# A change to a kernel

A Trainium2 kernel in raw Bass. Each change is traced through the code before it is run; then its result is given, and at the end why.

## The inputs

The reference program's inputs, by name, type and shape:

~~~text
x: float32 [3125, 128]
src: int32 [53125]
dst: int32 [53125]
edge_attr_128: float32 [53125, 128]
edge_weight1: float32 [53125, 1]
L0_gnn_W0: float32 [128, 256]
L0_gnn_as0: float32 [4, 64]
L0_gnn_ad0: float32 [4, 64]
L0_gnn_b0: float32 [256]
L0_gnn_W1: float32 [256, 256]
L0_gnn_as1: float32 [4, 64]
L0_gnn_ad1: float32 [4, 64]
L0_gnn_b1: float32 [256]
L0_gnn_W2: float32 [256, 128]
L0_gnn_as2: float32 [1, 128]
L0_gnn_ad2: float32 [1, 128]
L0_gnn_b2: float32 [128]
L1_gnn_W0: float32 [128, 128]
L1_gnn_att_src0: float32 [4, 32]
L1_gnn_att_dst0: float32 [4, 32]
L1_gnn_b0: float32 [128]
L1_gnn_W1: float32 [128, 128]
L1_gnn_att_src1: float32 [4, 32]
L1_gnn_att_dst1: float32 [4, 32]
L1_gnn_b1: float32 [128]
L2_gnn_gamma: float32 [128]
L2_gnn_beta: float32 [128]
L2_gnn_Wt: float32 [256, 128]
L2_gnn_bt: float32 [128]
L2_gnn_Wq: float32 [128, 128]
L2_gnn_bq: float32 [128]
L2_gnn_Wk: float32 [128, 128]
L2_gnn_bk: float32 [128]
L2_gnn_Wv: float32 [128, 128]
L2_gnn_bv: float32 [128]
L3_gnn_W1: float32 [128, 128]
L3_gnn_b1: float32 [128]
L3_gnn_W2: float32 [128, 128]
L3_gnn_b2: float32 [128]
~~~

## The kernel

This version passes the check below. Parts that the changes do not touch are left out, as marked.

~~~python
import concourse.bass as bass
from concourse import mybir
from contextlib import ExitStack
import math
f32 = mybir.dt.float32
bf16 = mybir.dt.bfloat16
i32 = mybir.dt.int32
u32 = mybir.dt.uint32
ALU = mybir.AluOpType
ACT = mybir.ActivationFunctionType
AX = mybir.AxisListType
ds = bass.ds
N = 3125
E = 53125
P = 128
NB = -(-N // P)
LASTN = N - (NB - 1) * P
D = 128
# ... lines 19 to 25 left out
NT = T0[NCH]
RM = 4 * KM
RW_REC = 132
NEG = -float(2 ** 100)
FAR = 9999.0
SLOPE = 0.2
EPS_SM = 1e-16
# ... lines 33 to 38 stand in the diff
    shape = list(a.shape)
    shape[axis] = n
    return a.to_broadcast(shape)
def rows(ap1d):
    return ap1d.partition_broadcast(P)
class Sig:
    def __init__(self, handle):
        self.h = handle
        self.base = 0
        self.total = 0
    def stage(self, n):
        self.base = self.total
        self.total += n
    def at(self, i):
        return self.base + i + 1
def gnn(nc, T, out):
    ctx = ExitStack()
    sb = lambda n, s, d=f32: ctx.enter_context(nc.sbuf_tensor(n, s, d))
    sem = lambda n: ctx.enter_context(nc.semaphore(n))
    sig = lambda n: Sig(sem(n))
    with ctx:
        ident = sb("ident", [P, P])
# ... lines 61 to 63 left out
        ones = sb("ones", [P, P])
# ... lines 65 to 71 left out
        WA = sb("WA", [P, 2, 264])
        brow = sb("brow", [P, 4, 256])
        minus = sb("minus", [P, 1])
        bank = [ctx.enter_context(nc.psum_tensor(f"bank{i}", [P, 512], f32)) for i in range(8)]
        v_step, a_step, s_load = sem("vector_step"), sem("act_step"), sem("s_load")
        count = {"v": 0, "a": 0, "load": 0}
        def link(v, ins):
            count["v"] += 1
            ins.then_inc(v_step, 1)
            v.wait_ge(v_step, count["v"])
# ... lines 82 to 85 left out
        def load(eng, dst, src):
            count["load"] += 16
            eng.dma_start(dst, src).then_inc(s_load, 16)
        def loaded(eng):
            eng.wait_ge(s_load, count["load"])
        rec_d = nc.dram_tensor("sorted_edges", [P * NT, RW_REC], f32).ap()
        rec_v = rec_d.rearrange("(p t) f -> p t f", p=P)
        def setup():
            with ExitStack() as c2:
                sb2 = lambda n, s, d=f32: c2.enter_context(nc.sbuf_tensor(n, s, d))
# ... lines 96 to 109 left out
                base = sb2("base", [P, NB])
# ... lines 111 to 143 left out
                with nc.Block() as block:
# ... lines 145 to 169 left out
                    def _(g):
# ... lines 171 to 180 left out
                        own(g.affine_select(out=ident[:, :], in_=ident[:, :], compare_op=ALU.not_equal, fill=1.0,
                                            base=0, pattern=[[-1, P]], channel_multiplier=1))
# ... lines 183 to 192 left out
                        own(g.affine_select(out=tri[:, :], in_=ones[:, :], compare_op=ALU.is_gt, fill=0.0,
                                            base=0, pattern=[[1, P]], channel_multiplier=-1))
# ... lines 195 to 197 left out
                        own(g.affine_select(out=later[:, :], in_=later[:, :], compare_op=ALU.is_ge, fill=0.0,
                                            base=0, pattern=[[1, P]], channel_multiplier=-1))
# ... lines 200 to 224 left out
                    def _(v):
# ... lines 226 to 265 left out
                        def place(k):
# ... lines 267 to 379 left out
                    def _(a):
                        for k, (c0, n) in enumerate(HG):
                            a.wait_ge(s_hist, c0 + n)
                            a.activation(CNT[:, :, c0:c0 + n], psH[k % 2][:, 0:n * NB].rearrange("p (c h) -> p h c", h=NB),
                                         ACT.Copy).then_inc(s_cnt, 1)
                        for q in range(NG4):
# ... lines 386 to 388 left out
                            a.activation(evT[q % 2][:, :, :], psE[q % 2][:, :].rearrange("p (c e) -> p c e", e=P), ACT.Copy).then_inc(s_evc, 1)
# ... lines 390 to 393 left out
                            a.activation(rec[k % 3][:, 4 * i:4 * i + 4, 0:D], psW[q % 2][:, :].rearrange("p (c e) -> p c e", e=P),
                                         ACT.Copy).then_inc(s_rec, 1)
        setup()
        X = sb("X", [P, NB, D])
        Z = sb("Z", [P, NB, 264])
        acc = sb("acc", [P, NB, 264])
        ring = sb("ring", [P, 3 * KM, 264])
        ring_flat = ring[:, :, :].rearrange("p t c -> p (t c)")
        Y = ring_flat[:, 0:NB * 256].rearrange("p (b c) -> p b c", c=256)
        free = [NB * 256 + NB * (D + 1)]
        def carve(*shape):
            n = math.prod(shape)
            part = ring_flat[:, free[0]:free[0] + n]
# ... lines 407 to 420 stand in the diff
        Vp = sb("Vp", [P, NB, 12], bf16)
        own_z = sb("own_z", [P, NB, 4])
        F = sb("F", [RM, NCH, P + 2], bf16)
        FA = sb("FA", [RM, NCH, P], bf16)
        FB = sb("FB", [RM, NCH, P], bf16)
        cmF = sb("cmF", [1, NT])
# ... lines 427 to 441 left out
        dl = sb("dl", [1, 4])
        fac = sb("fac", [1, 8])
        oh1 = sb("oh1", [1, P])
        dFr, dLr, eqr, sgr = sb("dFr", [1, KM]), sb("dLr", [1, KM + 1]), sb("eqr", [1, KM]), sb("sgr", [1, KM])
        at = [sb(f"at{i}", [P, KM]) for i in range(2)]
        zE = sb("zE", [P, KM])
# ... lines 448 to 507 stand in the diff
            halves[0] += 2
            mark = halves[0]
            with nc.Block() as block:
                @block.vector
                def _(v):
                    before(v)
                    v.nop().then_inc(s_half, 1)
                    if after:
                        v.wait_ge(s_half, mark)
                        after(v)
                @block.scalar
                def _(a):
                    a.wait_ge(s_half, mark - 1)
                    act_step(a).then_inc(s_half, 1)
        z_in, scans, ends, steps, back, backs, w_done, p_done, fac_done, pt_done, put_done, scale_in, scaled = (sig(n) for n in (
# ... lines 523 to 531 left out
        gathered = [sem(f"gathered{i}") for i in range(4)]
        landed = [0, 0, 0, 0]
        meta_in = [sem(f"meta_in{i}") for i in range(4)]
        odt_in = [sem(f"odt_in{i}") for i in range(2)]
        odt_marks = [0, 0]
        odt_out = [sem(f"odt_stored{i}") for i in range(2)]
        ev_in = [sem(f"ev_in{i}") for i in range(4)]
# ... lines 539 to 560 left out
        def block_values(eng, t0, n):
            values = []
# ... lines 563 to 568 left out
        class BlockValues:
            def __init__(self, eng):
                self.eng, self.kept = eng, {}
# ... lines 572 to 579 left out
        class Softmax:
            def __init__(self, Hn, own, slope):
                self.Hn, self.own, self.slope = Hn, own, slope
            def scan_steps(self, v, c):
                K, R = SIZES[c], self.Hn * SIZES[c]
# ... lines 585 to 678 left out
            def rescale(self, v, c, b, C):
# ... lines 680 to 683 left out
                a4 = acc[:, ds(b, 1), 0:RW].rearrange("p a (h c) -> p (a h) c", h=Hn)
# ... lines 685 to 688 left out
        def gat_edges(table, C, Hn, own, build, following=None):
            W1 = C + 1
            RW = Hn * W1
# ... lines 692 to 710 left out
            def share(c, q, n):
# ... lines 712 to 718 left out
            with nc.Block() as block:
# ... lines 720 to 755 left out
                def _(v):
# ... lines 757 to 762 left out
                    def masks(c):
# ... lines 764 to 772 left out
                        first, last = psF[:, 0:K], psF[:, 32:32 + K + 1]
# ... lines 774 to 930 left out
                def _(a):
# ... lines 932 to 944 left out
                    def keep_dst_terms(c):
                        K, R = SIZES[c], Hn * SIZES[c]
# ... lines 947 to 951 left out
                    def keep_src_terms(c):
                        K, R = SIZES[c], Hn * SIZES[c]
# ... lines 954 to 957 left out
                    def put(c):
                        K, R = SIZES[c], Hn * SIZES[c]
# ... lines 960 to 1010 left out
        def edge_attention(table, following):
# ... lines 1012 to 1026 left out
            def share(c, q, n):
# ... lines 1028 to 1030 left out
            with nc.Block() as block:
# ... lines 1032 to 1042 left out
                def _(g):
                    for c in range(NCH):
                        for i in range(SIZES[c]):
                            if c >= 2 and i % 4 == 0:
                                g.wait_ge(sum_done.h, sum_done.at(T0[c - 2] // 4 + min(i, SIZES[c - 2] - 1) // 4))
                            g.indirect_dma_start(
                                out=G2[:, gslot(c, i), :], out_offset=None, in_=table,
                                in_offset=bass.IndirectOffsetOnAxis(ap=meta[:, T0[c] + i, 0:1], axis=0)).then_inc(gathered[c % 2], 16)
                @block.vector
                def _(v):
# ... lines 1053 to 1071 left out
                    def attn(c):
                        K = SIZES[c]
# ... lines 1074 to 1096 left out
                    values = BlockValues(v)
# ... lines 1098 to 1127 left out
                def _(pe):
# ... lines 1129 to 1140 left out
                    def logits(c):
                        K = SIZES[c]
# ... lines 1143 to 1154 left out
                    values = BlockValues(pe)
# ... lines 1156 to 1178 left out
                def _(a):
# ... lines 1180 to 1184 left out
                    def put(c):
                        K = SIZES[c]
# ... lines 1187 to 1197 left out
        def edge_sums(table, following):
# ... lines 1199 to 1204 left out
            with nc.Block() as block:
                @block.sync
                def _(sp):
                    following.load(sp)
# ... lines 1209 to 1218 left out
                def _(v):
# ... lines 1220 to 1226 left out
                    values = BlockValues(v)
# ... lines 1228 to 1254 left out
        def loads_of(pairs):
            with nc.Block() as block:
                @block.sync
                def _(sp):
                    for dst, src in pairs:
                        load(sp, dst, src)
                    loaded(sp)
        def vector_part(program):
            with nc.Block() as block:
# ... lines 1264 to 1275 stand in the diff
            r = small[:, 0, 0:NB * Hn].rearrange("p (b h) -> p b h", h=Hn)
# ... lines 1277 to 1300 stand in the diff
            if following:
                prep_count[0] += 16 * following.loads
            return prep_count[0]
        bias_row = brow[:, :, :].rearrange("p r c -> p (r c)")[:, 256:520]
        class GatWeights:
            def __init__(self, name, K, W, a_s, a_d, b, C, Hn, shift):
                self.name, self.kt, self.W, self.a_s, self.a_d, self.b = name, K // P, W, a_s, a_d, b
                self.C, self.Hn, self.shift = C, Hn, shift
                self.HC, self.RW = Hn * C, Hn * (C + 1)
                self.cols = self.RW + Hn
                self.loads = 2 + self.kt + (0 if shift is None else 1)
            def load(self, sp):
                HC = self.HC
                sp.dma_start(brow[:, 1, 0:HC], rows(self.a_s.rearrange("h c -> (h c)"))).then_inc(s_prep, 16)
                sp.dma_start(brow[:, 2, 0:HC], rows(self.a_d.rearrange("h c -> (h c)"))).then_inc(s_prep, 16)
                for k in range(self.kt):
                    sp.dma_start(self.raw(k), self.W[k * P:(k + 1) * P, :]).then_inc(s_prep, 16)
                if self.shift is not None:
                    sp.dma_start(brow[:, 0, 0:HC], rows(self.b)).then_inc(s_prep, 16)
            def raw(self, k):
                return (brow[:, 3, 0:self.HC], wrow[:, 0:self.HC])[k]
            def prepare(self, v):
                HC, RW, Hn, C = self.HC, self.RW, self.Hn, self.C
                hc = lambda ap: ap.rearrange("p (h c) -> p h c", h=Hn)
                tmp = small[:, :, :].rearrange("p r c -> p (r c)")[:, 0:HC]
                for k in range(self.kt):
# ... lines 1327 to 1329 left out
                    link(v, v.reduce_sum(own[:, :, C], hc(tmp), AX.X))
                    link(v, v.tensor_tensor(tmp, self.raw(k), brow[:, 2, 0:HC], ALU.mult))
                    link(v, v.reduce_sum(WA[:, k, RW:RW + Hn], hc(tmp), AX.X))
                if self.shift is not None:
                    link(v, v.memset(bias_row, 0.0))
                    link(v, v.tensor_scalar(bias_row[:, 0:RW].rearrange("p (h c) -> p h c", h=Hn)[:, :, 0:C], hc(brow[:, 0, 0:HC]),
                                            self.shift, None, ALU.add))
# ... lines 1337 to 1343 stand in the diff
        class Projection:
            def __init__(self, src, K, W, cols, func=ACT.Copy):
                self.src, self.kt, self.W, self.cols, self.func = src, K // P, W, cols, func
                for x in (turned, kept, made, stored):
                    x.stage(NB)
            def turn(self, pe, b):
                if b >= 4:
                    pe.wait_ge(kept.h, kept.at(b - 4))
                for k in range(self.kt):
                    ins = pe.transpose(bank[b % 4][:, k * P:(k + 1) * P], self.src[:, b, k * P:(k + 1) * P], ident[:, :])
                ins.then_inc(turned.h, 1)
            def keep(self, a, b):
                a.wait_ge(turned.h, turned.at(b))
                if b >= 4:
                    a.wait_ge(made.h, made.at(b - 4))
                a.activation(xTs[b % 4][:, 0:self.kt, :], bank[b % 4][:, 0:self.kt * P].rearrange("p (k e) -> p k e", e=P),
                             self.func).then_inc(kept.h, 1)
            def multiply(self, pe, b):
                pe.wait_ge(kept.h, kept.at(b))
                if b >= 4:
                    pe.wait_ge(stored.h, stored.at(b - 4))
                for k in range(self.kt):
                    ins = pe.matmul(bank[4 + b % 4][:, 0:self.cols], xTs[b % 4][:, k, :], self.W[:, k, 0:self.cols],
                                    start=(k == 0), stop=(k == self.kt - 1))
                ins.then_inc(made.h, 1)
            def store(self, v, b, bias=None):
                v.wait_ge(made.h, made.at(b))
                x = bank[4 + b % 4][:, 0:self.cols]
                if bias is None:
                    ins = v.tensor_scalar(Z[:, b, 0:self.cols], x, 0.0, None, ALU.add)
                else:
                    ins = v.tensor_tensor(Z[:, b, 0:self.cols], x, bias, ALU.add)
                ins.then_inc(stored.h, 1)
            def multiply_all(self, pe, ready):
                for b in range(NB + 2):
                    if b < NB:
                        if ready and b % GB5 == 0:
                            pe.wait_ge(rows_ready.h, rows_ready.at(b // GB5))
# ... lines 1382 to 1393 left out
        def split_terms(v, w, own_edge):
            C, Hn, RW = w.C, w.Hn, w.RW
# ... lines 1396 to 1408 left out
        def table_of(w):
            return nc.dram_tensor(f"table_{w.name}", [NB * P, w.RW], f32).ap()
        def first_table(w):
            loads_before(w)
            table = table_of(w)
            pr = Projection(X, D, WA, w.cols)
            with nc.Block() as block:
                @block.sync
                def _(sp):
                    w.load(sp)
                    send_table(sp, table, w.RW)
                @block.vector
                def _(v):
                    v.wait_ge(s_prep, prep_count[0])
                    w.prepare(v)
                    v.nop().then_inc(rows_ready.h, 1)
                    for b in range(NB):
                        pr.store(v, b, bias_row[:, 0:w.cols])
                    split_terms(v, w, True)
                @block.tensor
                def _(pe):
                    rows_ready.stage(1)
                    pe.wait_ge(rows_ready.h, rows_ready.at(0))
                    pr.multiply_all(pe, False)
                @block.scalar
                def _(a):
                    for b in range(NB):
                        pr.keep(a, b)
# ... lines 1437 to 1447 stand in the diff
            f1, f2, top = view(0), view(1), view(2)
            den = head_rows(acc, C, Hn)[:, :, :, C]
            mx, zo = acc[:, :, RW:RW + Hn], own_z[:, :, 0:Hn]
            def before(v):
                link(v, v.tensor_scalar(top, den, 0.0, NEG, ALU.is_equal, ALU.mult))
                link(v, v.tensor_tensor(f1, mx, top, ALU.add))
                link(v, v.tensor_tensor(top, f1, zo, ALU.max))
                link(v, v.tensor_tensor(f1, f1, top, ALU.subtract))
                link(v, v.tensor_tensor(f2, zo, top, ALU.subtract))
            both = small[:, 0:2, 0:NB * Hn]
            def after(v):
                link(v, v.tensor_tensor(top, den, f1, ALU.mult))
                link(v, v.scalar_tensor_tensor(top, top, EPS_SM, f2, ALU.add, ALU.add))
                link(v, v.reciprocal(top, top))
                link(v, v.tensor_tensor(f1, f1, top, ALU.mult))
                link(v, v.tensor_tensor(f2, f2, top, ALU.mult))
# ... lines 1464 to 1466 left out
        def elu_table(w):
            f1, f2 = own_factors(64, 4)
            a4, z4 = head_rows(acc, 64, 4), head_rows(Z, 64, 4)
# ... lines 1470 to 1472 left out
            table = table_of(w)
# ... lines 1474 to 1476 left out
                def _(sp):
                    send_table(sp, table, w.RW)
# ... lines 1479 to 1502 left out
                def _(pe):
                    pr.multiply_all(pe, True)
# ... lines 1505 to 1521 left out
        def relu_table(w, prev_C, prev_H):
            a4 = head_rows(acc, prev_C, prev_H)
            rows_ready.stage(NG5)
            table = table_of(w)
            pr = Projection(Yl, D, WA, w.cols, ACT.Relu)
            with nc.Block() as block:
                @block.sync
                def _(sp):
                    send_table(sp, table, w.RW)
                @block.vector
                def _(v):
                    r = denominators(v, a4[:, :, :, prev_C], prev_H)
                    def average(g):
                        b = part5(g)
                        y = Yl[:, b, :]
                        link(v, v.tensor_tensor(y.rearrange("p b (h c) -> p b h c", h=prev_H), a4[:, b, :, 0:prev_C],
                                                bc(r[:, b, :], 3, prev_C), ALU.mult))
                        v.tensor_tensor(y, y, bc(brow[:, 0, 0:D], 1, GB5), ALU.add).then_inc(rows_ready.h, 1)
# ... lines 1540 to 1547 left out
                def _(pe):
                    pr.multiply_all(pe, True)
                @block.scalar
                def _(a):
                    for g in range(NG5):
                        for b in range(g * GB5, (g + 1) * GB5):
                            pr.keep(a, b)
                        clear_acc(a, g)
            return table
        def plain_table(w, src):
            table = table_of(w)
# ... lines 1559 to 1561 left out
                def _(sp):
                    send_table(sp, table, w.RW)
                @block.vector
                def _(v):
                    for b in range(NB):
                        pr.store(v, b)
                    split_terms(v, w, False)
                @block.tensor
                def _(pe):
                    pr.multiply_all(pe, False)
                @block.scalar
                def _(a):
                    for b in range(NB):
                        pr.keep(a, b)
                    for g in range(NG5):
                        clear_acc(a, g)
            return table
        class Loads:
            def __init__(self, *pairs):
                self.pairs, self.loads = pairs, len(pairs)
            def load(self, sp):
                for dst, src in self.pairs:
                    sp.dma_start(dst, src).then_inc(s_prep, 16)
            def prepare(self, v):
                pass
        def centred(v, g):
            x = X[:, part5(g), :]
            mean, var = small[:, 1, part5(g)], small[:, 2, part5(g)]
# ... lines 1590 to 1596 left out
        s_var, s_root = sig("variance_ready"), sig("root_ready")
        def norm_table(w):
# ... lines 1599 to 1603 left out
            table = table_of(w)
            pr = Projection(X, D, WA, w.cols)
            with nc.Block() as block:
                @block.sync
                def _(sp):
                    send_table(sp, table, w.RW)
                @block.vector
                def _(v):
                    def normed(g):
# ... lines 1613 to 1620 left out
                        x, var = centred(v, g)
                        v.tensor_scalar(var, var, EPS_LN, None, ALU.add).then_inc(s_var.h, 1)
                    def scaled(g):
                        x, root = X[:, part5(g), :], small[:, 2, part5(g)]
                        v.wait_ge(s_root.h, s_root.at(g))
                        link(v, v.reciprocal(root, root))
                        v.tensor_tensor(x, x, bc(root, 2, D), ALU.mult).then_inc(rows_ready.h, 1)
# ... lines 1628 to 1639 left out
                def _(pe):
                    pr.multiply_all(pe, True)
                @block.scalar
                def _(a):
                    def root(g):
                        x = small[:, 2, part5(g)]
                        a.wait_ge(s_var.h, s_var.at(g))
                        a.activation(x, x, ACT.Sqrt).then_inc(s_root.h, 1)
# ... lines 1648 to 1654 left out
                            root(g + 2)
            return table
        s_raw, s_tw, s_comp, s_wready, s_bias = (sig(n) for n in (
            "raw_weights_turned", "turned_weights_kept", "key_weights_ready", "scaled_weights_ready", "bias_sums_ready"))
        s_part = [sig(f"key_part{i}") for i in range(4)]
        def key_table(prev_C, prev_H):
            a4 = head_rows(acc, prev_C, prev_H)
            rows_ready.stage(NG5)
            for x in (*s_part, s_var, s_root):
                x.stage(NG5)
            for x in (s_raw, s_tw, s_comp, s_wready, s_bias):
                x.stage(2)
            table = nc.dram_tensor("table_l2", [NB * P, D], f32).ap()
            pr = Projection(X, D, WA, 257)
            roots = small[:, 2, 0:2 * NB].rearrange("p (i b) -> p i b", i=2)
            r2 = roots[:, 1, :]
            oz = own_z[:, :, :].rearrange("p b c -> p (b c)")
            gamma, beta, bq, bk = (oz[:, i:i + 1] for i in range(4))
            both = WA[:, 1, 0:257]
            flat = brow[:, :, :].rearrange("p r c -> p (r c)")
            bt, rawq, rawk = flat[:, 256:513], flat[:, 768:896], flat[:, 896:1024]
            QKf = Z[:, :, D:257]
            with nc.Block() as block:
                @block.sync
                def _(sp):
                    send_table(sp, table, D)
                @block.vector
                def _(v):
                    r = denominators(v, a4[:, :, :, prev_C], prev_H)
                    def normed(g):
# ... lines 1685 to 1690 left out
                        x, var = centred(v, g)
# ... lines 1692 to 1696 left out
                        v.tensor_copy(var, raised).then_inc(s_var.h, 1)
                    def scaled(g):
                        x, root = X[:, part5(g), :], roots[:, 0, part5(g)]
                        v.wait_ge(s_root.h, s_root.at(g))
                        link(v, v.reciprocal(root, root))
                        v.tensor_tensor(x, x, bc(root, 2, D), ALU.mult).then_inc(rows_ready.h, 1)
# ... lines 1703 to 1739 left out
                def _(a):
                    a.wait_ge(s_prep, prep_count[0])
# ... lines 1742 to 1744 left out
                    a.wait_ge(s_raw.h, s_raw.at(0))
                    a.activation(keyR[:, D:2 * D], bank[6][:, 0:P], ACT.Copy)
                    a.activation(qT, bank[6][:, P:2 * P], ACT.Copy).then_inc(s_tw.h, 1)
                    a.wait_ge(s_comp.h, s_comp.at(0))
                    a.activation(both[:, D:257], bank[7][:, 0:129], ACT.Copy).then_inc(s_wready.h, 1)
                    a.wait_ge(s_wready.h, s_wready.at(0))
                    a.activation(WA[:, 0, 0:257], both, ACT.Copy, scale=gamma).then_inc(s_wready.h, 1)
                    a.wait_ge(s_bias.h, s_bias.at(0))
                    a.activation(bias2, bank[6][:, 0:257], ACT.Copy).then_inc(s_bias.h, 1)
                    def high(g):
                        a.wait_ge(stored.h, stored.at((g + 1) * GB5 - 1))
                        a.activation(acc[:, part5(g), 0:132], ones[:, 0:1].unsqueeze(1).to_broadcast([P, GB5, 132]), ACT.Copy, scale=0.0)
                        a.activation(QKhi[:, part5(g), :], QKf[:, part5(g), :], ACT.Copy).then_inc(s_part[0].h, 1)
                    def root(g):
                        x = roots[:, :, part5(g)]
                        a.wait_ge(s_var.h, s_var.at(g))
                        a.activation(x, x, ACT.Sqrt).then_inc(s_root.h, 1)
# ... lines 1762 to 1770 left out
                    high(NG5 - 1)
                    for g in range(NG5):
                        a.wait_ge(s_part[1].h, s_part[1].at(g))
                        a.activation(QKmid[:, part5(g), :], QKf[:, part5(g), :], ACT.Copy).then_inc(s_part[2].h, 1)
                    a.wait_ge(s_table, table_count[0])
                    for g in range(NG5):
# ... lines 1777 to 1804 stand in the diff
            loads_of([(X[:, 0:NB - 1, :], x[0:(NB - 1) * P, :].rearrange("(b p) c -> p b c", p=P)),
                      (X[0:LASTN, NB - 1, :], x[(NB - 1) * P:N, :])])
        W0a = GatWeights("l0a", D, T["L0_gnn_W0"], T["L0_gnn_as0"], T["L0_gnn_ad0"], T["L0_gnn_b0"], 64, 4, -1.0)
        W0b = GatWeights("l0b", 256, T["L0_gnn_W1"], T["L0_gnn_as1"], T["L0_gnn_ad1"], T["L0_gnn_b1"], 64, 4, -1.0)
        W0c = GatWeights("l0c", 256, T["L0_gnn_W2"], T["L0_gnn_as2"], T["L0_gnn_ad2"], T["L0_gnn_b2"], 128, 1, 0.0)
        W1a = GatWeights("l1a", D, T["L1_gnn_W0"], T["L1_gnn_att_src0"], T["L1_gnn_att_dst0"], T["L1_gnn_b0"], 32, 4, None)
# ... lines 1811 to 1819 left out
        loads_of([(brow[:, 0, 0:D], rows(T["L1_gnn_b1"]))])
        flat = brow[:, :, :].rearrange("p r c -> p (r c)")
        oz = own_z[:, :, :].rearrange("p b c -> p (b c)")
        column = lambda x: x.rearrange("(a b) -> a b", b=1)
        gat_edges(table1b, 32, 4, False, False, Loads(
            (oz[:, 0:1], column(T["L2_gnn_gamma"])), (oz[:, 1:2], column(T["L2_gnn_beta"])),
# ... lines 1826 to 1865 stand in the diff
    from concourse import mybir as _mybir
    from concourse.bass_utils import run_bass_kernel_spmd as _run
    nc = _bacc.Bacc("TRN2", target_bir_lowering=False, num_devices=1)
    arrays, T = {}, {}
    for name, a in inputs.items():
        a = _np.ascontiguousarray(a)
        arrays[f"in_{name}"] = a
        T[name] = nc.dram_tensor(f"in_{name}", a.shape, _mybir.dt.from_np(a.dtype), kind="ExternalInput").ap()
# ... lines 1874 to 1877 left out
~~~

## The check

Each version is built for the chip and then run in the instruction-level simulator with its race detector on. The run must end, and the outputs must be finite and agree with the reference within bounds. A version can fail by a data race, a semaphore race, a deadlock, NaN or inf, wrong values, a read of memory that it has not written, or a refusal by the build. The simulator fills memory that was never written with NaN and refuses most reads of bytes that still belong to an earlier tile. The race detector takes semaphore waits and drains, with what follows from them, as order. Queue order serves between TensorE's matmuls and transposes, except in the row-tile case below; on another engine it does not order a compute instruction's write after an earlier compute instruction's read, whatever the distance. It also counts as data races, when nothing orders them, two engines on one PSUM bank and 32-partition quadrant, reads included; two matmuls from different row tiles of one tiling mode into one bank and quadrant; and two Pool instructions in which different Q7 cores both read or both write the same 16 partitions, the cores being counted from each operand's start partition. A wait on an engine's compute instruction covers its earlier compute instructions. Most reads of SBUF or PSUM bytes last written under another tensor's name are refused, padding included.

## Change 1, to the kernel above

~~~diff
--- before.py
+++ after.py
@@ -33,6 +33,7 @@
 EPS_LN = 1e-5
 SB = 16
 NBAT = EC // SB
+GB5 = 5
 assert NT * P >= E + NB * (P - 1) and EC % SB == 0 and all(k % 4 == 0 for k in SIZES)
 def bc(ap, axis, n):
     a = ap.unsqueeze(axis)
@@ -407,14 +408,12 @@
             free[0] += n
             names = "abc"[:len(shape)]
             return part.rearrange(f"p ({' '.join(names)}) -> p {' '.join(names)}", **dict(zip(names, shape)))
-        WR, vec, wtmp = carve(2, 256), carve(2, 256), carve(256)
         xTs = [carve(2, P) for i in range(4)]
         scratch = carve(5, D)
         keyR, qT, bias2, turnedW = carve(257), carve(P), carve(257), carve(P)
         QKhi, QKmid = (acc[:, :, 132:264].bitcast(bf16)[:, :, o:o + 129] for o in (0, 130))
         QKlo = Z[:, :, :].bitcast(bf16)[:, :, 0:129]
-        xs = [carve(256) for i in range(2)]
-        xT = [carve(2, P) for i in range(2)]
+        xT5 = [carve(GB5, P) for i in range(2)]
         QKp = Z[:, :, :].rearrange("p b c -> p (b c)").bitcast(bf16)[:, 0:NB * 3 * 129].rearrange("p (b q c) -> p b q c", q=3, c=129)
         small = sb("small", [P, 4, NB * 4])
         wrow = sb("wrow", [P, 256])
@@ -448,60 +447,6 @@
         pE = [sb(f"pE{i}", [P, KM]) for i in range(2)]
         prod = [x[:, :, :].rearrange("p t e -> p (t e)").bitcast(f32)[:, 0:129] for x in Ob]
         odt_d = nc.dram_tensor("dst_onehots", [P, NT, P], bf16).ap()
-        nm_in, nm_tr, nm_ev, nm_mm, nm_out = (sem(n) for n in ("nm_in", "nm_tr", "nm_ev", "nm_mm", "nm_out"))
-        nm_base = [0]
-        def node_matmul(src, K, W, cols, store, bias=None, less=0.0):
-            kt = K // P
-            B = nm_base[0]
-            nm_base[0] += NB
-            psM, psN = bank[0:2], bank[2:4]
-            def w(eng, s, b, back):
-                if b >= back:
-                    eng.wait_ge(s, b + (B + 1 - back))
-            with nc.Block() as block:
-                @block.vector
-                def _(v):
-                    def stage(b, s):
-                        w(v, nm_tr, b, 2)
-                        v.tensor_scalar(xs[s][:, 0:K], src[:, b, :], less, None, ALU.subtract).then_inc(nm_in, 1)
-                    stage(0, 0)
-                    stage(1, 1)
-                    for b in range(NB):
-                        if b + 2 < NB:
-                            stage(b + 2, b % 2)
-                        w(v, nm_mm, b, 0)
-                        store(v, b, psN[b % 2][:, 0:cols], bias).then_inc(nm_out, 1)
-                @block.tensor
-                def _(pe):
-                    def tr(b, s):
-                        w(pe, nm_in, b, 0)
-                        w(pe, nm_ev, b, 2)
-                        for k in range(kt):
-                            ins = pe.transpose(psM[s][:, k * P:(k + 1) * P], xs[s][:, k * P:(k + 1) * P], ident[:, :])
-                        ins.then_inc(nm_tr, 1)
-                    tr(0, 0)
-                    for b in range(NB):
-                        if b + 1 < NB:
-                            tr(b + 1, (b + 1) % 2)
-                        w(pe, nm_ev, b, 0)
-                        w(pe, nm_out, b, 2)
-                        for k in range(kt):
-                            ins = pe.matmul(psN[b % 2][:, 0:cols], xT[b % 2][:, k, :], W[:, k, 0:cols],
-                                            start=(k == 0), stop=(k == kt - 1))
-                        ins.then_inc(nm_mm, 1)
-                @block.scalar
-                def _(a):
-                    for b in range(NB):
-                        w(a, nm_tr, b, 0)
-                        w(a, nm_mm, b, 2)
-                        a.activation(xT[b % 2][:, 0:kt, :], psM[b % 2][:, 0:kt * P].rearrange("p (k e) -> p k e", e=P),
-                                     ACT.Copy).then_inc(nm_ev, 1)
-        def into(dst, cols):
-            def store(v, b, ps, bias):
-                if bias is not None:
-                    return v.tensor_tensor(dst[:, b, 0:cols], ps, bias, ALU.add)
-                return v.tensor_scalar(dst[:, b, 0:cols], ps, 0.0, None, ALU.add)
-            return store
         s_half = sem("s_half")
         halves = [0]
         def vector_act_vector(before, act_step, after):
@@ -1264,12 +1209,6 @@
                 @block.vector
                 def _(v):
                     program(v)
-        def store_table(table, cols):
-            with nc.Block() as block:
-                @block.sync
-                def _(sp):
-                    load(sp, table.rearrange("(b p) c -> p b c", p=P), Z[:, :, 0:cols])
-                    loaded(sp)
         def head_rows(ap, C, Hn):
             return ap[:, :, 0:Hn * (C + 1)].rearrange("p b (h c) -> p b h c", h=Hn)
         def denominators(v, den, Hn):
@@ -1277,24 +1216,6 @@
             link(v, v.tensor_scalar(r, den, EPS_SM, None, ALU.add))
             link(v, v.reciprocal(r, r))
             return r
-        def row(i, cols):
-            return bc(brow[:, i, 0:cols], 1, NB)
-        def layernorm_into(src, dst, tmp, gamma=None, beta=None):
-            mean, var = small[:, 1, 0:NB], small[:, 2, 0:NB]
-            def before(v):
-                link(v, v.reduce_sum(mean, src, AX.X))
-                link(v, v.tensor_scalar(mean, mean, 1.0 / D, None, ALU.mult))
-                link(v, v.tensor_tensor(src, src, bc(mean, 2, D), ALU.subtract))
-                link(v, v.tensor_tensor(tmp, src, src, ALU.mult))
-                link(v, v.reduce_sum(var, tmp, AX.X))
-                link(v, v.tensor_scalar(var, var, 1.0 / D, EPS_LN, ALU.mult, ALU.add))
-            def after(v):
-                link(v, v.reciprocal(var, var))
-                link(v, v.tensor_tensor(dst, src, bc(var, 2, D), ALU.mult))
-                if gamma is not None:
-                    link(v, v.tensor_tensor(dst, dst, gamma, ALU.mult))
-                    link(v, v.tensor_tensor(dst, dst, beta, ALU.add))
-            vector_act_vector(before, lambda a: a.activation(var, var, ACT.Sqrt), after)
         s_prep = sem("next_weights_loaded")
         prep_count = [0]
         def loads_before(following):
@@ -1337,7 +1258,6 @@
         turned, kept, made, stored = (sig(n) for n in ("block_turned", "block_kept", "block_multiplied", "block_stored"))
         rows_ready, s_table = sig("node_rows_ready"), sem("table_stored")
         table_count = [0]
-        GB5 = 5
         NG5 = NB // GB5
         assert NB % GB5 == 0
         part5 = lambda g: slice(g * GB5, (g + 1) * GB5)
@@ -1437,11 +1357,6 @@
                     for g in range(NG5):
                         clear_acc(a, g)
             return table
-        def heads_out(v, dst, C, Hn):
-            a4 = head_rows(acc, C, Hn)
-            r = denominators(v, a4[:, :, :, C], Hn)
-            link(v, v.tensor_tensor(dst.rearrange("p b (h c) -> p b h c", h=Hn), a4[:, :, :, 0:C], bc(r, 3, C), ALU.mult))
-            link(v, v.tensor_tensor(dst, dst, row(0, Hn * C), ALU.add))
         def own_factors(C, Hn):
             RW = Hn * (C + 1)
             view = lambda i: small[:, i, 0:NB * Hn].rearrange("p (b h) -> p b h", h=Hn)
@@ -1777,28 +1692,191 @@
                         a.wait_ge(s_part[3].h, s_part[3].at(g))
                         a.activation(QKlo[:, part5(g), :], QKf[:, part5(g), :], ACT.Copy)
             return table
-        def add_norm(src):
-            vector_part(lambda v: link(v, v.tensor_tensor(X[:, :, :], X[:, :, :], src, ALU.add)))
-            layernorm_into(X[:, :, :], X[:, :, :], Z[:, :, 0:D])
-        def transposed_weight(dst):
-            halves[0] += 1
-            mark = halves[0]
-            with nc.Block() as block:
-                @block.tensor
-                def _(pe):
-                    pe.transpose(bank[0][:, 0:P], WR[:, 0, 0:D], ident[:, :]).then_inc(s_half, 1)
-                @block.vector
-                def _(v):
-                    v.wait_ge(s_half, mark)
-                    link(v, v.tensor_copy(dst, bank[0][:, 0:P]))
         Yl, Yr = Y[:, :, 0:D], Y[:, :, D:2 * D]
-        def finish(src):
+        class GroupProjection:
+            def __init__(self, src, W, bias, first, xT5, steps):
+                self.src, self.W, self.bias, self.first, self.xT5 = src, W, bias, first, xT5
+                self.turned, self.kept, self.made, self.stored = steps
+                for x in steps:
+                    x.stage(NG5)
+            def place(self, base, i):
+                return bank[base + i // 4][:, i % 4 * P:(i % 4 + 1) * P]
+            def product(self, i):
+                return self.place(self.first + 2, i)
+            def products(self):
+                return (bank[self.first + 2][:, :].rearrange("p (k e) -> p k e", e=P), bank[self.first + 3][:, 0:P])
+            def turn(self, pe, g):
+                if g:
+                    pe.wait_ge(self.kept.h, self.kept.at(g - 1))
+                for i in range(GB5):
+                    ins = pe.transpose(self.place(self.first, i), self.src[:, g * GB5 + i, :], ident[:, :])
+                ins.then_inc(self.turned.h, 1)
+            def keep(self, a, g):
+                a.wait_ge(self.turned.h, self.turned.at(g))
+                if g:
+                    a.wait_ge(self.made.h, self.made.at(g - 1))
+                a.activation(self.xT5[:, 0:4, :], bank[self.first][:, :].rearrange("p (k e) -> p k e", e=P), ACT.Copy)
+                a.activation(self.xT5[:, 4, :], bank[self.first + 1][:, 0:P], ACT.Copy).then_inc(self.kept.h, 1)
+            def multiply(self, pe, g):
+                pe.wait_ge(self.kept.h, self.kept.at(g))
+                if g:
+                    pe.wait_ge(self.stored.h, self.stored.at(g - 1))
+                for i in range(GB5):
+                    ins = pe.matmul(self.product(i), self.xT5[:, i, :], self.W, start=True, stop=self.bias is None)
+                    if self.bias is not None:
+                        ins = pe.matmul(self.product(i), ones[0:1, 0:P], self.bias, start=False, stop=True)
+                ins.then_inc(self.made.h, 1)
+            def relu(self, a, g, to):
+                a.wait_ge(self.made.h, self.made.at(g))
+                four, one = self.products()
+                a.activation(to[:, g * GB5:g * GB5 + 4, 0:D], four, ACT.Relu)
+                a.activation(to[:, g * GB5 + 4, 0:D], one, ACT.Relu).then_inc(self.stored.h, 1)
+        first_steps, second_steps = ([sig(f"{n}{i}") for n in ("five_turned", "five_kept", "five_multiplied", "five_stored")]
+                                     for i in range(2))
+        s_gelu, s_norm = sig("values_gelu"), sig("rows_normed")
+        def root_of(a, g):
+            x = small[:, 2, part5(g)]
+            a.wait_ge(s_var.h, s_var.at(g))
+            a.activation(x, x, ACT.Sqrt).then_inc(s_root.h, 1)
+        def variance_of(v, g):
+            x, var = centred(v, g)
+            v.tensor_scalar(var, var, EPS_LN, None, ALU.add).then_inc(s_var.h, 1)
+        def scaled_rows(v, g):
+            x, root = X[:, part5(g), :], small[:, 2, part5(g)]
+            v.wait_ge(s_root.h, s_root.at(g))
+            link(v, v.reciprocal(root, root))
+            v.tensor_tensor(x, x, bc(root, 2, D), ALU.mult).then_inc(s_norm.h, 1)
+        def message_table():
+            for x in (rows_ready, s_var, s_root, s_gelu, s_norm):
+                x.stage(NG5)
+            for x in (s_raw, s_tw):
+                x.stage(1)
+            table = nc.dram_tensor("table_l3", [NB * P, D], f32).ap()
+            values = GroupProjection(Yl, WA[:, 0, 0:D], None, 0, xT5[0], first_steps)
+            messages = GroupProjection(X, turnedW, brow[0:1, 2, 0:D], 4, xT5[1], second_steps)
+            share = own_z[:, :, 0:1]
             with nc.Block() as block:
                 @block.sync
                 def _(sp):
-                    load(sp, out[0:(NB - 1) * P, :].rearrange("(b p) c -> p b c", p=P), src[:, 0:NB - 1, :])
-                    load(sp, out[(NB - 1) * P:N, :], src[0:LASTN, NB - 1, :])
+                    for g in range(NG5):
+                        sp.wait_ge(messages.stored.h, messages.stored.at(g))
+                        sp.dma_start(table[g * GB5 * P:(g + 1) * GB5 * P, :].rearrange("(b p) c -> p b c", p=P),
+                                     Z[:, part5(g), 0:D]).then_inc(s_table, 16)
+                    table_count[0] += 16 * NG5
+                    sp.wait_ge(s_table, table_count[0])
+                @block.vector
+                def _(v):
+                    r = denominators(v, acc[:, :, D:D + 1], 1)
+                    link(v, v.tensor_tensor(share, acc[:, :, D:D + 1], r, ALU.mult))
+                    def average(g):
+                        v.tensor_tensor(Yl[:, part5(g), :], acc[:, part5(g), 0:D], bc(r[:, part5(g), 0], 2, D), ALU.mult).then_inc(
+                            rows_ready.h, 1)
+                    def with_bias(g):
+                        v.wait_ge(values.made.h, values.made.at(g))
+                        for i in range(GB5):
+                            b = g * GB5 + i
+                            ins = v.scalar_tensor_tensor(Z[:, b, 0:D], brow[:, 0, 0:D], share[:, b, :], values.product(i), ALU.mult, ALU.add)
+                        ins.then_inc(values.stored.h, 1)
+                    def normed(g):
+                        v.wait_ge(s_gelu.h, s_gelu.at(g))
+                        link(v, v.tensor_tensor(X[:, part5(g), :], X[:, part5(g), :], Yr[:, part5(g), :], ALU.add))
+                        variance_of(v, g)
+                    average(0)
+                    average(1)
+                    v.wait_ge(s_prep, prep_count[0])
+                    for s in range(NG5 + 2):
+                        if s < NG5:
+                            with_bias(s)
+                        if s >= 2:
+                            scaled_rows(v, s - 2)
+                        if 1 <= s <= NG5:
+                            normed(s - 1)
+                        if s + 2 < NG5:
+                            average(s + 2)
+                @block.tensor
+                def _(pe):
+                    pe.wait_ge(s_prep, prep_count[0])
+                    pe.transpose(bank[4][:, 0:P], WA[:, 1, 0:D], ident[:, :])
+                    pe.transpose(bank[4][:, P:2 * P], wrow[:, 0:D], ident[:, :]).then_inc(s_raw.h, 1)
+                    def value_rows(g):
+                        pe.wait_ge(rows_ready.h, rows_ready.at(g))
+                        values.turn(pe, g)
+                        values.multiply(pe, g)
+                    value_rows(0)
+                    pe.wait_ge(s_tw.h, s_tw.at(0))
+                    for s in range(NG5 + 2):
+                        if s + 1 < NG5:
+                            value_rows(s + 1)
+                        if s >= 2:
+                            pe.wait_ge(s_norm.h, s_norm.at(s - 2))
+                            messages.turn(pe, s - 2)
+                            messages.multiply(pe, s - 2)
+                @block.scalar
+                def _(a):
+                    def gelu(g):
+                        a.wait_ge(values.stored.h, values.stored.at(g))
+                        a.activation(Yr[:, part5(g), :], Z[:, part5(g), 0:D], ACT.Gelu).then_inc(s_gelu.h, 1)
+                    a.wait_ge(s_raw.h, s_raw.at(0))
+                    a.activation(turnedW, bank[4][:, 0:P], ACT.Copy)
+                    a.activation(WA[:, 1, D:2 * D], bank[4][:, P:2 * P], ACT.Copy).then_inc(s_tw.h, 1)
+                    values.keep(a, 0)
+                    for s in range(NG5 + 2):
+                        if s < NG5:
+                            gelu(s)
+                        if s + 1 < NG5:
+                            values.keep(a, s + 1)
+                        if 1 <= s <= NG5:
+                            root_of(a, s - 1)
+                        if s >= 2:
+                            messages.keep(a, s - 2)
+                            messages.relu(a, s - 2, Z)
+                        if s < NG5:
+                            a.activation(acc[:, part5(s), 0:D], ones[:, 0:1].unsqueeze(1).to_broadcast([P, GB5, D]), ACT.Copy, scale=0.0)
+            return table
+        def result():
+            for x in (rows_ready, s_var, s_root, s_norm):
+                x.stage(NG5)
+            sums = GroupProjection(Yl, WA[:, 1, D:2 * D], brow[0:1, 3, 0:D], 0, xT5[0], first_steps)
+            with nc.Block() as block:
+                @block.sync
+                def _(sp):
+                    for g in range(NG5):
+                        sp.wait_ge(s_norm.h, s_norm.at(g))
+                        b0, b1 = g * GB5, min((g + 1) * GB5, NB - 1)
+                        load(sp, out[b0 * P:b1 * P, :].rearrange("(b p) c -> p b c", p=P), X[:, b0:b1, :])
+                    load(sp, out[(NB - 1) * P:N, :], X[0:LASTN, NB - 1, :])
                     loaded(sp)
+                @block.vector
+                def _(v):
+                    def total(g):
+                        v.tensor_tensor(Yl[:, part5(g), :], acc[:, part5(g), 0:D], X[:, part5(g), :], ALU.add).then_inc(rows_ready.h, 1)
+                    def normed(g):
+                        v.wait_ge(sums.stored.h, sums.stored.at(g))
+                        link(v, v.tensor_tensor(X[:, part5(g), :], X[:, part5(g), :], Yr[:, part5(g), :], ALU.add))
+                        variance_of(v, g)
+                    total(0)
+                    total(1)
+                    for s in range(NG5 + 1):
+                        if s + 2 < NG5:
+                            total(s + 2)
+                        if s < NG5:
+                            normed(s)
+                        if s:
+                            scaled_rows(v, s - 1)
+                @block.tensor
+                def _(pe):
+                    for g in range(NG5):
+                        pe.wait_ge(rows_ready.h, rows_ready.at(g))
+                        sums.turn(pe, g)
+                        sums.multiply(pe, g)
+                @block.scalar
+                def _(a):
+                    sums.keep(a, 0)
+                    for s in range(NG5):
+                        sums.relu(a, s, Yr)
+                        if s + 1 < NG5:
+                            sums.keep(a, s + 1)
+                        root_of(a, s)
         def read_x():
             x = T["x"]
             vector_part(lambda v: link(v, v.memset(X[:, NB - 1, :], 0.0)))
@@ -1826,40 +1904,12 @@
             (oz[:, 2:3], column(T["L2_gnn_bq"])), (oz[:, 3:4], column(T["L2_gnn_bk"])),
             (flat[:, 256:384], rows(T["L2_gnn_bt"])), (flat[:, 768:896], T["L2_gnn_Wq"]), (flat[:, 896:1024], T["L2_gnn_Wk"]),
             (WA[:, 1, 0:D], T["L2_gnn_Wt"][0:D, :])))
-        edge_attention(key_table(32, 4), Loads())
-        loads_of([(WA[:, 0, 0:D], T["L2_gnn_Wv"]), (brow[:, 0, 0:D], rows(T["L2_gnn_bv"]))])
-        def averages(v):
-            r = denominators(v, acc[:, :, D:D + 1], 1)
-            link(v, v.tensor_tensor(Yl, acc[:, :, 0:D], r.to_broadcast([P, NB, D]), ALU.mult))
-            link(v, v.tensor_tensor(small[:, 1, 0:NB].rearrange("p (b a) -> p b a", a=1), acc[:, :, D:D + 1], r, ALU.mult))
-        vector_part(averages)
-        node_matmul(Yl, D, WA, D, into(Z, D))
-        def value_bias(v):
-            link(v, v.tensor_tensor(Yl, bc(small[:, 1, 0:NB], 2, D), row(0, D), ALU.mult))
-            link(v, v.tensor_tensor(Z[:, :, 0:D], Z[:, :, 0:D], Yl, ALU.add))
-        vector_act_vector(value_bias, lambda a: a.activation(Yl, Z[:, :, 0:D], ACT.Gelu), None)
-        vector_part(lambda v: link(v, v.tensor_tensor(Yl, Yl, X[:, :, :], ALU.add)))
-        add_norm(Yl)
-        loads_of([(WR[:, 0, 0:D], T["L3_gnn_W1"]), (brow[:, 0, 0:D], rows(T["L3_gnn_b1"])),
-                  (brow[:, 1, 0:D], rows(T["L3_gnn_b2"]))])
-        transposed_weight(WA[:, 0, 0:D])
-        node_matmul(X[:, :, :], D, WA, D, into(Z, D), brow[:, 0, 0:D])
-        table3 = nc.dram_tensor("table_l3", [NB * P, D], f32).ap()
-        def relu(v, dst):
-            link(v, v.tensor_scalar(dst, dst, 0.0, None, ALU.max))
-        def messages(v):
-            relu(v, Z[:, :, 0:D])
-            link(v, v.memset(acc[:, :, 0:D], 0.0))
-        vector_part(messages)
-        store_table(table3, D)
-        edge_sums(table3, Loads())
-        loads_of([(WR[:, 0, 0:D], T["L3_gnn_W2"])])
-        transposed_weight(WA[:, 0, 0:D])
-        vector_part(lambda v: link(v, v.tensor_tensor(Yl, acc[:, :, 0:D], X[:, :, :], ALU.add)))
-        node_matmul(Yl, D, WA, D, into(Yr, D), brow[:, 1, 0:D])
-        vector_part(lambda v: relu(v, Yr))
-        add_norm(Yr)
-        finish(X)
+        edge_attention(key_table(32, 4), Loads(
+            (WA[:, 0, 0:D], T["L2_gnn_Wv"]), (WA[:, 1, 0:D], T["L3_gnn_W1"]), (wrow[:, 0:D], T["L3_gnn_W2"]),
+            (brow[:, 0, 0:D], rows(T["L2_gnn_bv"])), (brow[0:1, 2, 0:D], T["L3_gnn_b1"].unsqueeze(0)),
+            (brow[0:1, 3, 0:D], T["L3_gnn_b2"].unsqueeze(0))))
+        edge_sums(message_table(), Loads())
+        result()
 def kernel(**inputs):
     import numpy as _np
     import concourse.bacc as _bacc
~~~

### Trace

1. The diff, hunk by hunk.
 - `GB5 = 5` moves to module level; the inner definition goes.
 - `WR, vec, wtmp`, `xs`, `xT` leave the carve; `xT5` (two of 5×128) enters.
 - `node_matmul`, `into` and the `nm_*` semaphores go.
 - `store_table`, `row`, `layernorm_into`, `heads_out`, `add_norm`, `transposed_weight`, `finish` go.
 - `GroupProjection`, `message_table`, `result` and their signals enter, on banks 0 to 7, `Yl`, `Yr`, `Z`, `X`, `acc`, `small`, `own_z`, `WA`, `brow`, `wrow`.
 - The tail becomes `edge_attention(key_table, Loads(6 pairs))`, `edge_sums(message_table(), Loads())`, `result()`.

2. Space. NB = ceil(3125/128) = 25, NG5 = 5, LASTN = 53. Out of the carve: 512+512+256 + 512 + 512 = 2304 floats. In: 2×640 = 1280. The carve shrinks, so `ring` still holds it. `free[0]` starts at 25·256 + 25·129, past Y, so `xT5` does not overlap `Yl`/`Yr`. Closed.

3. Who still uses `vec`, `wtmp`, `WR`, `row`? The printed remaining code uses none of them; the unprinted parts cannot be checked. `raw(k)` uses `brow` and `wrow`, `own_factors` uses `small`. `bc(..., GB5)` sees the module name.

4. Preloads during `edge_attention`. `following.load(sp)` writes `WA[:,0,0:128]`, `WA[:,1,0:128]`, `wrow`, `brow[:,0]`, `brow[0:1,2]`, `brow[0:1,3]`. Are these read in the edge phase? `WA` and `brow` serve `key_table`, whose block ends first. `own_z` gamma and beta likewise. `edge_attention` lines are left out; its printed operands are `G2`, `meta` and the table. `loads` = 6, so `prep_count` grows by 96 through the counting helper. It returns the count, and both Vector and TensorE wait `prep_count[0]` in `message_table`. `b1.unsqueeze(0)` is [1,128] against `brow[0:1,2,0:128]`: shapes agree.

5. Is `prep_count` raised for this load? The old call passed `Loads()` with 0 loads through the same parameter, and the l1b `gat_edges` call passes a `Loads` of pairs. The helper's line `prep_count[0] += 16 * following.loads` is printed; whether `edge_attention` calls it lies in left-out lines, while `edge_sums` prints `following.load(sp)`. Nothing printed contradicts it.

6. Banks in `message_table`. `values.first` = 0: turn in banks 0,1, product in 2,3. `messages` first = 4: 4,5 and 6,7. `place(base,4)` is bank base+1 columns 0:128. The two weight transposes go to bank 4 columns 0:256. ScalarE reads bank 4 (`turnedW`, `WA[:,1,128:256]`) and raises `s_tw`. TensorE waits `s_tw` before its loop, and `messages.turn` writes bank 4 later, so that is ordered. `value_rows(0)` touches banks 0 to 3 only.

7. Bank conflicts within a group. TensorE `turn(g)` waits `kept(g-1)`, raised by the second ScalarE activation; a wait on an engine's compute instruction covers its earlier compute instructions, so bank 0's read is done too. `multiply(g)` waits `stored(g-1)` before writing banks 2,3. For `values`, stored comes from Vector after the fifth `scalar_tensor_tensor`; for `messages`, from the second ReLU. Vector reads banks 2,3 after `made(g)`. Closed for g = 0, 2, 4.

8. Accumulation: `start=True` on each product clears the bits of the whole bank on its quadrants. The pair product + bias runs back to back before the next `start`, and the bias one finds its columns' bits set. Earlier finished columns keep data. The bias operands are `ones[0:1,0:128]` and `brow[0:1,2,0:128]`, K = 1, both at partition 0. Row tiles: a K = 1 matmul occupies a row group while the K = 128 one spans the array; do they count as different row tiles in one bank? The PSUM page speaks of row tiles of one tiling mode; a K=1 and a K=128 matmul are not two tiles of one mode at different rows, and both start at row 0. Closed.

9. `xT5` reuse: `keep(g)` waits `made(g-1)`, whose last matmul follows all reads. Weights: `values` W is `WA[:,0,0:128]`, waited by `s_prep`. `turnedW` lies in the carve; but the ring is the gather buffer of `edge_attention`, finished at the block's end. Was it "last written under another tensor's name"? `G2` may be a view of ring, and all ring views share the handle. `turnedW` is rewritten before use.

10. Vector. `denominators(v, acc[:,:,D:D+1], 1)` yields `r` [P,25,1] in `small[:,0]`; `link` orders. `share` = `own_z[:,:,0:1]`; gamma and others in `own_z` were last read in `key_table`. `average(g)` reads `r[:,part5,0]` and writes `Yl`. `with_bias` reads `share[:,b,:]`, linked. Its one PSUM input is `product(i)`; in0 `brow[:,0]` is SBUF. Legal.

11. Does `average(s+2)` overwrite something? `Yl` part g is written once per g. `Z` is written by `with_bias(g)`; gelu(g) reads after `values.stored(g)`; `messages.relu(g)` writes `Z` part g on ScalarE after reading it by gelu on ScalarE. Same-engine write after read: queue order does not serve. Relu(g) waits `messages.made(g)`, which follows `messages.kept`, `turned`, `s_norm(g)`, Vector `normed(g)`, which waits `s_gelu(g)`. Ordered.

12. acc clear: at s, ScalarE zeroes `acc[:,part5(s),0:128]`, read by `average(s)` on Vector. Order: gelu(s) waited `values.stored(s)`, a Vector instruction after `average(s)` in queue order (average(s) issued at s−2), covered as an earlier one. `acc[:,:,128]` is not touched.

13. `small`: mean in row 1, var in row 2, `r` in row 0; `root_of(g)` waits `s_var`, Vector waits `s_root`. `centred(v,g)` is partly left out; in `key_table` and `norm_table` the same use holds `scratch`. Vector re-use of `scratch` is in `link`ed lines presumably; the printed code calls it per group.

14. X: `scaled_rows(s−2)` and `normed(s−1)` touch different groups. `centred` leaves X subtracted; is `x` ordered with the final multiply? `s_root(g)` follows `s_var(g)`, after it on Vector. Good.

15. Liveness at s=0. Vector: with_bias(0) needs `values.made(0)`, from TensorE `value_rows(0)`, from `values.keep(0)`. ScalarE first waits `s_raw`, raised by transposes ahead of it. Fine. s=1: TensorE `value_rows(2)` needs `kept(1)` and `stored(1)`. TensorE at loop s=0 does `value_rows(1)`: needs `stored(0)`, `kept(1)`; ScalarE s=0: gelu(0), keep(1) wants `made(0)`. Vector s=1: with_bias(1), then normed(0), average(3). ScalarE s=1: gelu(1), keep(2) needs `turned(2)`, TensorE s=1 needs rows_ready(2) from Vector s=0. Then root(0), needs s_var(0) from Vector s=1. Vector s=2: with_bias(2) needs `made(2)`, from keep(2), available; scaled_rows(0) needs root(0), available. TensorE s=2: value_rows(3) needs `kept(3)`, ScalarE s=2 after gelu(2): available. Then messages(0): s_norm(0); ScalarE s=2 root(1) needs normed(1) in Vector s=2, then keep(0), relu(0). `multiply(messages,0)` needs keep(0). Vector s=3: with_bias(3) needs made(3): available. Last trips, s=5,6 run only scaled, root and messages. No cycle.

16. Store: `sp` waits `messages.stored(g)`, sends Z; later `edge_sums` gathers after `s_table` full. Signals `turned`… unstaged by others. `first_steps` and `second_steps` come from a generator of two lists, unpacked properly; second_steps staged once, first_steps twice with equal totals.

17. `result`. `Yl` from total(g): X plus acc; `xT5[0]`, `Yl`, `Yr` lie in `ring`, after edge_sums. `sums.W` is `WA[:,1,128:256]`, bias `brow[0:1,3]`: untouched by `edge_sums` with empty `Loads`. Vector order: normed(s) writes X part s, whereas total(s) read X part s earlier on Vector: ordered through `sums.stored(s)`, after rows_ready(s). ScalarE: relu(0), keep(1), root(0); relu(1) needs made(1), TensorE's multiply(1) needs stored(0), kept(1). Live. `relu` writes `Yr`, `normed` reads after stored.

18. Output: g=4 gives b0=20, b1=24, rows 2560 to 3072, then 53 rows. `load` raises count and final `loaded` waits all; earlier partial counts are never waited on. The shared `s_load` is waited at the full sum only.

19. Forecast: the riskiest access is the ScalarE clear of `acc`, closed by gelu's wait on `values.stored`, alongside relu over `Z`, closed through `s_norm`. What remains is left-out code: the body of `centred` and `edge_attention`'s use of `WA`, `brow` and `wrow`. No printed line fails, so a pass is expected.

Verdict before the run: it passes the check (chance of passing: 77 in 100).

### Result

The version deadlocked.

~~~text
DeadlockException: Deadlock detected!
simulate(): machine quiescent with 43 timeline(s) still parked — deadlock:
  core 0 I-112269: parked on SemWait { wait: SyncWait { sync_type: semaphore, id: 214, ant_name: Some("five_stored1"), wait_mode: sem_ge_imm, wait_value: Some(1), wait_reg: None }, receive_overhead_ns: 0 }
  core 0 I-112291: parked on SemWait { wait: SyncWait { sync_type: semaphore, id: 209, ant_name: Some("five_multiplied0"), wait_mode: sem_ge_imm, wait_value: Some(1), wait_reg: None }, receive_overhead_ns: 7 }
[cut]
~~~

## Trying a fix

`five_multiplied0` at 1 is Vector's wait in `with_bias(0)`: ScalarE reaches that count only in `keep(1)`, behind `gelu(0)`, which needs Vector's first store. So Vector has passed `s_prep`, and `values.keep(a, 0)` has likely not run. ScalarE stands before it on `s_raw.at(0)`. `key_table` stages 2 on `s_raw`, so `stage(1)` in `message_table` makes that wait 3. The printed `key_table` lines wait `s_raw` only at index 0 and raise `s_tw` once; likely each is raised once there, leaving 2 after the new transposes. `five_stored1` at 1 is the store queue behind this. Reusing both signals set it off; `s_tw` would stop TensorE likewise. The repair can use counts owned by this handshake. Fresh signals supply them without resting on `key_table`'s left-out increments; the other reused signals stage and raise NG5.

~~~diff
--- before.py
+++ after.py
@@ -1750,4 +1750,5 @@
             for x in (rows_ready, s_var, s_root, s_gelu, s_norm):
                 x.stage(NG5)
+            s_raw, s_tw = sig("message_weights_turned"), sig("message_weights_kept")
             for x in (s_raw, s_tw):
                 x.stage(1)
~~~

Both waits become 1, and each new signal is raised once: by the second weight transpose and by the second ScalarE copy. `keep(0)` then runs and the pipeline of groups can start. The patch takes two more semaphores; the printed id 214 leaves room below 256. What weighs more is whatever the deadlock hid: the K = 1 bias matmuls and the numbers of the new tail, none of them yet run. Chance of passing: 79 in 100.

The patched version gave wrong values.

~~~text
output 0 (3125, 128): relative error 2.241e-01 (under 2e-2 is asked for); farthest at (671, 43): 0.015280134044587612 for -1.2172701358795166
~~~

### A second try, on top of the first

The first fault is gone: the run now ends and reaches the comparison. A second one that it hid shows, a relative error of 2.241e-01 against 2e-2. Before the change the rows `X` entered the third layer's sum twice. The old tail wrote gelu into `Yl`, added `X` to `Yl`, then called `add_norm(Yl)`, whose first line added `Yl` to `X`: the norm took 2X + gelu. In `message_table`, `normed` adds only `Yr` to `X`, so the norm takes X + gelu, and messages, sums and output inherit the shift. The repair must supply the second `X`, before `variance_of`. One `scalar_tensor_tensor` with the immediate 2.0 does it at that line. The same shape in `result` is right: the old tail ran `add_norm(Yr)` on a plain relu, with `X` once.

~~~diff
--- before.py
+++ after.py
@@ -1781,5 +1781,5 @@
                     def normed(g):
                         v.wait_ge(s_gelu.h, s_gelu.at(g))
-                        link(v, v.tensor_tensor(X[:, part5(g), :], X[:, part5(g), :], Yr[:, part5(g), :], ALU.add))
+                        link(v, v.scalar_tensor_tensor(X[:, part5(g), :], X[:, part5(g), :], 2.0, Yr[:, part5(g), :], ALU.mult, ALU.add))
                         variance_of(v, g)
                     average(0)
~~~

The patched line restores 2X + gelu with the same operands, waits and `link`, so order and space stay as they were. The other formulas match the old tail: share times `bv`, both weights transposed, `b1` and `b2` added before the ReLU, `acc` plus `X` in `total`. What could still fail is a further difference in values within the left-out body of `centred` or in the preloaded weights, which is less likely. Chance of passing: 91 in 100.

The patched version passed the check.

The run confirms both mends: the build with fresh signals ended, and with 2X + gelu restored the values agree; it was not run on a chip. The patch cures both faults and adds no wait, only two more semaphores. The first try's single raises in `key_table` rested on left-out lines; its run bears out that the reused counts were at fault. If `s_raw` and `s_tw` are each raised once there, staging 1 for these two in `key_table` is another place to mend. The second hunk was not run alone.

## Why change 1 failed

The class `Sig` decides the first fault: `stage` sets `base` from the total reserved, not from the increments made, so an over-reserved stage does no harm until the signal is staged again, and then every later wait on it asks for too much. No printed stage of these signals followed `key_table` before the change. A chip would hang too: the Trainium skill's page on debugging hangs names unsatisfiable semaphore waits as a cause. For the second, a rewrite must keep each term of the helpers it removes, and `add_norm` carried an addition of its own.

The trace in hindsight. The forecast was wrong. Step 15 failed: "ScalarE first waits `s_raw`, raised by transposes ahead of it. Fine." It took the transposes' one increment to be enough and never computed `s_raw.at(0)`. Its remark that the trips s=5,6 run only scaled, root and messages is also inexact, since Vector runs `normed(4)` at s=5; that had no part in the faults. The printed `x.stage(2)` in `key_table`, beside one `.then_inc(s_tw.h, 1)` and one wait on `s_raw.at(0)`, against two increments of `s_wready`, gave the warning that total and increments might differ. Step 16 counted stages only for the new `first_steps` and `second_steps`, not for the reused `s_raw` and `s_tw`. Step 19's "No printed line fails" was false.

No step compared the arithmetic of the removed tail with the new code, so the lost second `X` in `normed` of `message_table` went unseen. The deadlock hid it until the first try ran, and the patched version, which restores it, passed.

To carry over. When a change stages an existing `Sig` again, compare each earlier stage's count with the increments really made, then compute the first new `at(0)` as a number. When it replaces helpers, write out the old and the new formula and compare them term by term.
